# A change to a kernel

A Trainium2 kernel in raw Bass. Each change is traced through the code before it is run; then its result is given, and at the end why.

## The inputs

From the reference program:

~~~python
kernel_name = 'mk_conv_preact_d4_conv_nhwc64_99d737'
~~~

The reference program's inputs, by name, type and shape:

~~~text
x: float32 [4, 128, 64, 64]
L0_conv_W_in: float32 [256, 64]
L0_conv_conv_w: float32 [128, 4]
L0_conv_conv_b: float32 [128]
L0_conv_W_x: float32 [36, 128]
L0_conv_W_dt: float32 [128, 4]
L0_conv_b_dt: float32 [128]
L0_conv_A_log: float32 [128, 16]
L0_conv_Dp: float32 [128]
L0_conv_W_out: float32 [64, 128]
L1_conv_W_in: float32 [256, 64]
L1_conv_conv_w: float32 [128, 4]
L1_conv_conv_b: float32 [128]
L1_conv_W_x: float32 [36, 128]
L1_conv_W_dt: float32 [128, 4]
L1_conv_b_dt: float32 [128]
L1_conv_A_log: float32 [128, 16]
L1_conv_Dp: float32 [128]
L1_conv_W_out: float32 [64, 128]
L2_conv_conv_w: float32 [16, 128]
L2_conv_W1: float32 [3456, 3456]
L2_conv_b1: float32 [3456]
L2_conv_W2: float32 [3456, 3328]
L2_conv_b2: float32 [3328]
L2_conv_out_w: float32 [128, 13]
~~~

## The kernel

This version passes the check below. Parts that the changes do not touch are left out, as marked.

~~~python
import concourse.bass as bass
from concourse import mybir
from contextlib import ExitStack
fp32 = mybir.dt.float32
fp32r = mybir.dt.float32r
fp16 = mybir.dt.float16
bf16 = mybir.dt.bfloat16
ALU = mybir.AluOpType
ACT = mybir.ActivationFunctionType
AX = mybir.AxisListType
EXP_LN_TABLES = "natural_log_exp_and_others"
P = 128
B, T, N, F = 4, 128, 64, 64
PIX = N * F
G = F // 2
D = 128
S = 16
R = 4
TAPS = 4
BANK = 512
def wait(eng, sem, value):
    if isinstance(value, int) and value <= 0:
        return
    eng.wait_ge(sem, value)
# ... lines 25 to 32 left out
    def sb(self, name, shape, dt=fp32):
        return self.stack.enter_context(self.nc.sbuf_tensor(f"{self.tag}_{name}", shape, dt))
    def ps(self, name, shape, dt=fp32):
        return self.stack.enter_context(self.nc.psum_tensor(f"{self.tag}_{name}", shape, dt))
# ... lines 37 to 48 left out
            def _(sp):
                for s in self.taken:
                    sp.sem_clear(s)
        return self.stack.__exit__(*e)
def group_norm_stats(nc, sem, tag, X, C, scale_g, bias_g):
    with Memory(nc, tag) as m:
# ... lines 55 to 71 left out
        with nc.Block() as block:
# ... lines 73 to 108 left out
            def _(pe):
                pe.wait_ge(s_chain, 1)
                nc.tensor.matmul(mean_ps[:, 0:B * G], C["mean_of_pairs"][:, :], pair_sum[:, :],
                                 start=True, stop=True).then_inc(s_mean, 1)
                pe.wait_ge(s_chain, 6)
                nc.tensor.matmul(var_ps[:, 0:B * G], C["mean_of_sums"][:, :], spread[:, :],
                                 start=True, stop=True).then_inc(s_var, 1)
            @block.scalar
            def _(act):
                act.wait_ge(s_chain, 7)
                nc.scalar.activation(root[:, :], var[:, :], ACT.Sqrt).then_inc(s_root, 1)
def mamba_weights(nc, sem, tag, W, C, M):
    with Memory(nc, tag + "w") as m:
# ... lines 122 to 131 left out
        z_ps = m.ps("z_ps", [P, BANK])
        x_ps = m.ps("x_ps", [P, BANK])
# ... lines 134 to 138 left out
        s_turn = sem(f"{tag}_weights_transposed")
# ... lines 140 to 142 left out
        with nc.Block() as block:
            @block.sync
            def _(sp):
# ... lines 146 to 156 left out
            def _(act):
                act.wait_ge(s_load, 9 * 16)
                nc.scalar.activation(M["A"][:, :], M["A"][:, :], ACT.Exp).then_inc(s_exp, 1)
            @block.vector
            def _(dve):
                dve.wait_ge(s_load, 9 * 16)
                for k in range(TAPS):
                    back = TAPS - 1 - k
                    nc.vector.tensor_scalar(taps[:, back // 2, back % 2, :], w_in[:, 0, :], cw[:, k:k + 1], None,
                                            ALU.mult).then_inc(s_taps, 1)
                nc.vector.tensor_copy(taps[:, 2, 0, :], w_in[:, 1, :]).then_inc(s_taps, 1)
                nc.vector.tensor_scalar(M["neg_conv_b"][:, :], M["conv_b"][:, :], -1.0, None, ALU.mult)
                nc.vector.tensor_scalar(M["diag_Dp"][:, :], C["ident"][:, :], dp[:, 0:1], None, ALU.mult)
                dve.wait_ge(s_exp, 1)
                nc.vector.tensor_scalar(M["A"][:, :], M["A"][:, :], -1.0, None, ALU.mult)
# ... lines 172 to 180 stand in the diff
            @block.tensor
            def _(pe):
                pe.wait_ge(s_load, 9 * 16)
                pe.wait_ge(s_taps, TAPS + 1)
                ident = C["ident"]
                for k in range(2):
                    last = nc.tensor.transpose(tap_ps[:, k * D:(k + 1) * D],
                                               taps[:, k, :, :].rearrange("p c f -> p (c f)"), ident[:, :])
                last.then_inc(s_turn, 1)
                nc.tensor.transpose(z_ps[0:F, 0:D], taps[:, 2, 0, :], ident[:, :]).then_inc(s_turn, 1)
                nc.tensor.transpose(x_ps[:, 0:R + 2 * S], wx[:, :],
                                    ident[0:R + 2 * S, 0:R + 2 * S]).then_inc(s_turn, 1)
# ... lines 193 to 196 left out
def mamba_norm(nc, sem, tag, scale_g, bias_g, C, scale_c, bias_c):
    with Memory(nc, tag + "n") as m:
        rows = m.sb("rows", [1, 2, B, 2, F])
# ... lines 200 to 202 left out
        with nc.Block() as block:
            @block.vector
            def _(dve):
# ... lines 206 to 216 left out
            def _(pe):
                pe.wait_ge(s_rows, 8)
                for k in range(2):
                    for b in range(B):
                        nc.tensor.matmul(cols[:, k * B + b:k * B + b + 1],
                                         rows[0:1, k, b, :, :].rearrange("p c f -> p (c f)"),
                                         C["one"][0:1, 0:1], start=True, stop=True).then_inc(s_cols, 1)
CHUNK_N = 8
CHUNKS = B * N // CHUNK_N
# ... lines 226 to 543 stand in the diff
        def behind(c, par, s, lag):
# ... lines 545 to 557 stand in the diff
            act_unit(act, c, par, s)
            if prep:
# ... lines 560 to 607 stand in the diff
                for k in range(S):
                    act_prep(act, 0, 0, k)
                run(act, act_both)
            @block.vector
            def _(dve):
# ... lines 613 to 623 stand in the diff
                nc.gpsimd.memset(zero[:, :], 0.0).then_inc(s_edge, 1)
                for slot in range(DECAYS):
                    nc.gpsimd.memset(decay[:, slot, :].rearrange("p (q t) -> p q t", t=T)[:, :, 0:1],
                                     0.0).then_inc(s_zero, 1)
# ... lines 628 to 634 stand in the diff
ROWS = GRID * GRID * B
TOP = L // 10
OC = P // 10 + 1
HID = TOP * P + L
KT = HID // P
OUT = L * OC
WCOLS = 4 * BANK
WSLOTS = 4
ROWS_PER_BANK = 16
def top_blocks(nc, sem, tag, X, C, W, scale_g, bias_g):
    with Memory(nc, tag) as m:
# ... lines 646 to 659 left out
        xt = m.sb("xt", [P, 4, 2, P])
# ... lines 661 to 682 left out
        with Memory(nc, tag + "a") as a:
# ... lines 684 to 696 left out
            s_turn = sem(f"{tag}_choice_turned")
            s_pick = sem(f"{tag}_picker_ready")
            s_xt = sem(f"{tag}_block_turned")
# ... lines 700 to 703 left out
                def _(sp):
                    sp.dma_start(conv_w, W["conv_w"]).then_inc(s_load, 16)
                    sp.dma_start(out_w, W["out_w"]).then_inc(s_load, 16)
                    for i in range(WSLOTS):
                        load_tile(sp, i)
                @block.gpsimd
                def _(pool):
                    nc.gpsimd.memset(shift, 0.0).then_inc(s_clear, 1)
# ... lines 712 to 931 left out
    kept = {2: nc.dram_tensor(f"{tag}_kept2", (P, B * n2), fp32, kind="Internal").ap(),
            4: nc.dram_tensor(f"{tag}_kept4", (P, B * n4), fp32, kind="Internal").ap()}
# ... lines 934 to 937 left out
        for scale, n in ((4, n4), (2, n2)):
# ... lines 939 to 943 left out
        move(nc, sem, tag + "back", [(result[k][:, :, :].rearrange("p b n -> p (b n)"), kept[k]) for k in (2, 4)])
        for scale in (2, 4):
# ... lines 946 to 950 left out
        def _(sp):
            for dst, src in pairs:
                sp.dma_start(dst, src).then_inc(s, 16)
            sp.wait_ge(s, 16 * len(pairs))
def average(nc, sem, tag, X, pooled, scale_g, bias_g):
    with Memory(nc, tag + "v") as m:
        pair = m.sb("pair", [P, N * G])
# ... lines 958 to 985 left out
def attention(nc, sem, tag, C, n, small, full, small_out):
    W = min(BANK, n)
    NB = n // W
# ... lines 989 to 994 left out
    with Memory(nc, tag) as m:
# ... lines 996 to 1005 left out
        ident = m.sb("ident16", [P, P], fp16)
# ... lines 1007 to 1021 left out
        s_one = sem(f"{tag}_ones_set")
# ... lines 1023 to 1044 left out
        s_out = sem(f"{tag}_normalised")
        s_x = sem(f"{tag}_x_updated")
# ... lines 1047 to 1087 left out
            nc.tensor.transpose(t_ps[0:MT, 0:P], row_max[:, :], C["ident"][:, :]).then_inc(s_rt, 1)
# ... lines 1089 to 1147 left out
        def pe_sum(pe, block, par):
            wait(pe, s_log, block)
            if adders:
                wait(pe, s_add, (block + 1) * ADDS)
            for k in range(2):
                src = acc[k][:, par, :] if adders else e[:, k, :]
                last = nc.tensor.matmul(sum_ps[:, 0:W], ones[:, :], src, start=(k == 0), stop=(k == 1))
            last.then_inc(s_sum, 1)
# ... lines 1156 to 1207 left out
        SUM_AT, INVERSE_AT, OUT_AT, UPDATE_AT = 4, 5, 6, 7
# ... lines 1209 to 1249 left out
        with nc.Block() as block_:
            @block_.sync
            def _(sp):
                for b in range(B):
                    sp_close(sp, b)
# ... lines 1255 to 1270 left out
            def _(act):
                act.preload_act_table_set(EXP_LN_TABLES)
                act_close(act, 0)
                for b in range(B):
                    blocks(act, act_block, b)
                    act_inverse(act, (b + 1) * NB - 1, PAR)
                    if b + 1 < B:
                        act_close(act, b + 1)
            @block_.vector
            def _(dve):
                nc.vector.memset(ones[:, :], 1.0).then_inc(s_one, 1)
                nc.vector.memset(ones_row[:, :], 1.0).then_inc(s_one, 1)
                nc.vector.tensor_copy(ident[:, :], C["ident"][:, :]).then_inc(s_one, 1)
# ... lines 1284 to 1297 left out
            def _(pool):
                for b in range(B):
                    blocks(pool, pool_block, b)
                    pool_out(pool, b, NB - 1, (b + 1) * NB - 1, PAR)
def enlarge(nc, sem, tag, X, small, scale):
    w = N // scale
    half = scale // 2
    far = [(half - k - 0.5) / scale for k in range(half)]
    with Memory(nc, tag) as m:
        part = m.sb("part", [P, N * w])
# ... lines 1308 to 1310 left out
        with nc.Block() as block:
            @block.vector
            def _(dve):
# ... lines 1314 to 1327 left out
                for b in range(B):
                    src = small[:, b, :].rearrange("p (h w) -> p h w", w=w)
                    stretch(src, tall[:, :].rearrange("p (h s w) -> p h s w", s=scale, w=w),
                            part[:, 0:w * w].rearrange("p (h w) -> p h w", w=w))
                    stretch(tall[:, :].rearrange("p (h w) -> p w h", w=w),
                            wide[:, :].rearrange("p (h w s) -> p w s h", w=w, s=scale),
                            part[:, :].rearrange("p (h w) -> p w h", w=w))
                    xb = X[:, b * PIX:(b + 1) * PIX]
                    done(nc.vector.tensor_tensor(xb, xb, wide[:, :], ALU.add))
                    dve.wait_ge(s_step, n_step[0])
def constants(nc, sem, C, x, X):
# ... lines 1339 to 1369 stand in the diff
        @block.sync
        def _(sp):
            for b in range(B):
                sp.dma_start(out[b].rearrange("t n f -> t (n f)"), X[:, b * PIX:(b + 1) * PIX]).then_inc(s, 16)
            sp.wait_ge(s, B * 16)
def program(nc, ins, out):
    stack = ExitStack()
    with stack:
        def sem(name):
            return stack.enter_context(nc.semaphore(name))
        def sb(name, shape, dt=fp32):
            return stack.enter_context(nc.sbuf_tensor(name, shape, dt))
        X = sb("X", [P, B * PIX])
        C = {"ident": sb("ident", [P, P]), "mean_of_pairs": sb("mean_of_pairs", [P, P]),
             "mean_of_sums": sb("mean_of_sums", [P, P]), "one": sb("one", [P, P])}
# ... lines 1385 to 1397 stand in the diff
                    scale_c = lm.sb("scale_c", [P, CHUNKS])
                    bias_c = lm.sb("bias_c", [P, CHUNKS])
                    W = {k: ins[f"L{layer}_conv_{k}"] for k in
                         ("W_in", "conv_w", "conv_b", "W_x", "W_dt", "b_dt", "A_log", "Dp", "W_out")}
                    mamba_weights(nc, sem_l, tag, W, C, M)
                    group_norm_stats(nc, sem_l, tag + "g", X, C, scale_g, bias_g)
                    mamba_norm(nc, sem_l, tag, scale_g, bias_g, C, scale_c, bias_c)
                    mamba_layer(nc, sem_l, tag, X, C, M, scale_c, bias_c)
        group_norm_stats(nc, sem, "l2g", X, C, scale_g, bias_g)
        top_blocks(nc, sem, "l2", X, C, {k: ins[f"L2_conv_{k}"] for k in
                   ("conv_w", "W1", "b1", "W2", "b2", "out_w")}, scale_g, bias_g)
        group_norm_stats(nc, sem, "l3g", X, C, scale_g, bias_g)
# ... lines 1410 to 1424 left out
~~~

## The check

Each version is built for the chip and then run in the instruction-level simulator with its race detector on. The run must end, and the outputs must be finite and agree with the reference within bounds. A version can fail by a data race, a semaphore race, a deadlock, NaN or inf, wrong values, a read of memory that it has not written, or a refusal by the build. The simulator fills memory that was never written with NaN and refuses most reads of bytes that still belong to an earlier tile.

## Change 1, to the kernel above

~~~diff
--- before.py
+++ after.py
@@ -172,9 +172,11 @@
                 dve.wait_ge(s_turn, 5)
                 nc.vector.tensor_copy(wdt_t[:, :], dt_ps[0:R, 0:D]).then_inc(s_wdt, 1)
                 nc.vector.tensor_copy(M["w_u"][:, :], tap_ps[:, 0:2 * D])
-                nc.vector.tensor_copy(M["w_z"][:, :], z_ps[0:F, 0:D])
+                nc.vector.tensor_copy(M["w_z"][0:F, :], z_ps[0:F, 0:D])
+                nc.vector.memset(M["w_z"][F:P, :], 0.0)
                 for part in range(4):
-                    nc.vector.tensor_copy(M["w_bc"][:, part * 2 * S:(part + 1) * 2 * S], x_ps[:, R:R + 2 * S])
+                    nc.vector.tensor_copy(M["w_bc"][:, part * 2 * S:part * 2 * S + S], x_ps[:, R + part // 2 * S:R + part // 2 * S + S])
+                    nc.vector.tensor_copy(M["w_bc"][:, part * 2 * S + S:(part + 1) * 2 * S], x_ps[:, R:R + S])
                 nc.vector.tensor_copy(M["w_out"][:, :], out_ps[:, 0:F])
                 dve.wait_ge(s_fused, 1)
                 nc.vector.tensor_copy(M["w_dt"][:, :], f_ps[:, 0:D])
@@ -226,318 +228,276 @@
 COLS = CHUNK_N * F
 HALF = CHUNK_N // 2 * T
 TOK = 2 * HALF
-PARTS = 4 * 2 * S
-PREP_PE = ["turn"] + [f"{k}{h}" for h in range(2) for k in ("u", "z", "dt", "bc")]
-SHIFT = 5
+BLOCK = 2 * S
 LAG = 3
-DECAYS, DRIVES, STATES, C_ROWS, PRODUCTS = 2, 2, 2, 4, 4
-OUT_AT, ADD_AT = 12, 14
-PAIRED = (3, 15)
+PAIRS, DECAYS, STATES, C_ROWS = 2, 4, 4, 4
+C_AT = 2 * BLOCK
+GATE_AT, OUT_AT, ADD_AT = 2, 14, 15
+LOAD_AT, C_WRITE_AT = 8, 11
 def mamba_layer(nc, sem, tag, X, C, M, scale_c, bias_c):
+    c_dram = nc.dram_tensor(f"{tag}_c_rows", (2, S, TOK), fp32, kind="Internal").ap()
     with Memory(nc, tag) as m:
         xs = m.sb("xs", [P, CHUNK_N, 2, F])
-        xt = m.sb("xt", [P, 2, HALF])
-        zero = m.sb("zero", [P, CHUNK_N // 2])
-        u = m.sb("u", [P, 2, TOK])
+        xt = m.sb("xt", [P, TOK])
+        zero = m.sb("zero", [P, CHUNK_N])
+        u = m.sb("u", [P, TOK])
         dt = m.sb("dt", [P, 2, TOK])
         dtu = m.sb("dtu", [P, 2, TOK])
         sz = m.sb("sz", [P, 2, TOK])
-        bc = m.sb("bc", [PARTS, 2, TOK], bf16)
-        rest = m.sb("rest", [PARTS, HALF])
-        gu = m.sb("gu", [P, HALF])
-        gz = m.sb("gz", [P, HALF])
-        ed = m.sb("ed", [P, HALF])
-        pos = m.sb("pos", [P, HALF])
-        one_e = m.sb("one_e", [P, HALF])
-        ln_e = m.sb("ln_e", [P, HALF])
-        lost = m.sb("lost", [P, HALF])
+        bc = m.sb("bc", [P, 2, TOK], fp32r)
+        c_out = m.sb("c_out", [P, TOK])
+        gu = m.sb("gu", [P, TOK])
+        gz = m.sb("gz", [P, TOK])
+        ln_e = m.sb("ln_e", [P, TOK])
+        pos = m.sb("pos", [P, TOK])
         decay = m.sb("decay", [P, DECAYS, TOK])
-        drive = m.sb("drive", [P, DRIVES, TOK])
         state = m.sb("state", [P, STATES, TOK])
         c_row = m.sb("c_row", [P, C_ROWS, TOK])
-        hc = m.sb("hc", [P, PRODUCTS, TOK])
         yz = m.sb("yz", [P, TOK])
-        b_ps = [m.ps(f"b_ps{h}", [P, BANK]) for h in range(2)]
-        c_ps = [m.ps(f"c_ps{h}", [P, BANK]) for h in range(2)]
-        y_ps = [m.ps(f"y_ps{h}", [P, BANK]) for h in range(2)]
-        even_ps = m.ps("even_ps", [P, BANK])
-        odd_ps = m.ps("odd_ps", [P, BANK])
+        b_ps = [m.ps(f"b_ps{i}", [P, TOK]) for i in range(PAIRS)]
+        y_ps = m.ps("y_ps", [P, TOK])
+        prep_ps = m.ps("prep_ps", [P, TOK])
         s_xs = sem(f"{tag}_xs_loaded")
-        s_prep = sem(f"{tag}_prep_product")
+        s_turn = sem(f"{tag}_x_turned")
         s_edge = sem(f"{tag}_edges_cleared")
         s_xtr = sem(f"{tag}_xt_read_in")
         s_xt = sem(f"{tag}_xt_ready")
-        s_su = sem(f"{tag}_sigmoid_u")
-        s_sz = sem(f"{tag}_sigmoid_z")
+        s_pu = sem(f"{tag}_u_product")
+        s_gu = sem(f"{tag}_sigmoid_u")
         s_u = sem(f"{tag}_u_ready")
-        s_szr = sem(f"{tag}_silu_z_ready")
-        s_abs = sem(f"{tag}_dt_abs_relu_exp")
+        s_pbc = sem(f"{tag}_bc_product")
+        s_hi = sem(f"{tag}_bc_high")
+        s_cc = sem(f"{tag}_c_copied")
+        s_lo = sem(f"{tag}_bc_low")
+        s_cw = sem(f"{tag}_c_written")
+        s_pdt = sem(f"{tag}_dt_matmul")
+        s_pos = sem(f"{tag}_dt_relu")
+        s_abs = sem(f"{tag}_dt_abs_exp")
+        s_ln = sem(f"{tag}_ln_ready")
         s_one = sem(f"{tag}_one_plus_e")
-        s_ln = sem(f"{tag}_ln_ready")
         s_lost = sem(f"{tag}_lost_ready")
         s_log1p = sem(f"{tag}_log1p_ready")
         s_dt = sem(f"{tag}_dt_ready")
         s_dtu = sem(f"{tag}_dtu_ready")
-        s_hi = sem(f"{tag}_bc_high")
-        s_rest = sem(f"{tag}_bc_rest")
-        s_mid = sem(f"{tag}_bc_middle")
-        s_lo = sem(f"{tag}_bc_low")
+        s_pz = sem(f"{tag}_z_product")
+        s_gz = sem(f"{tag}_sigmoid_z")
+        s_sz = sem(f"{tag}_silu_z_ready")
         s_zero = sem(f"{tag}_starts_cleared")
         s_b = sem(f"{tag}_b_row")
-        s_c = sem(f"{tag}_c_row")
         s_decay = sem(f"{tag}_decay_ready")
         s_drive = sem(f"{tag}_drive_ready")
         s_scan = sem(f"{tag}_state_ready")
-        s_crow = sem(f"{tag}_c_copied")
+        s_crow = [sem(f"{tag}_c_row_loaded_{i}") for i in range(C_ROWS)]
         s_hc = sem(f"{tag}_hc_ready")
-        s_pair = sem(f"{tag}_pair_added")
         s_y = sem(f"{tag}_y_summed")
         s_yz = sem(f"{tag}_yz_ready")
         s_out = sem(f"{tag}_out_product")
         s_x = sem(f"{tag}_x_updated")
-        NPREP = len(PREP_PE)
         def half(h):
             return slice(h * HALF, (h + 1) * HALF)
-        def prep_at(c, name):
-            return c * NPREP + PREP_PE.index(name) + 1
-        def pairs_done(c, s):
-            return c * len(PAIRED) + PAIRED.index(s) + 1
-        def load_xs(sp, c):
-            wait(sp, s_prep, prep_at(c - 1, "turn"))
-            src = X[:, bass.ds(c * COLS, COLS)].rearrange("p (n f) -> p n f", f=F)
+        def load_xs(sp, n):
+            wait(sp, s_turn, n)
+            src = X[:, bass.ds(n * COLS, COLS)].rearrange("p (n f) -> p n f", f=F)
             sp.dma_start(xs[:, :, 0, :], src).then_inc(s_xs, 16)
             sp.dma_start(xs[1:P, :, 1, :], src[0:P - 1]).then_inc(s_xs, 16)
-        def pe_prep(pe, c, par, k):
-            ident = C["ident"]
+        def write_c(sp, n, par):
+            wait(sp, s_cc, n + 1)
+            sp.dma_start(c_dram[par], c_out[C_AT:C_AT + S, :]).then_inc(s_cw, 16)
+        def load_c(sp, c, par, s):
+            unit = c * S + s
+            if s == 0:
+                wait(sp, s_cw, 16 * (c + 1))
+            wait(sp, s_hc, unit + 1 - C_ROWS)
+            sp.dma_start(c_row[:, s % C_ROWS, :], c_dram[par, s].partition_broadcast(P)).then_inc(s_crow[s % C_ROWS], 16)
+        def pe_prep(pe, n, par, k):
             if k == 0:
-                wait(pe, s_xs, 32 * (c + 1))
-                wait(pe, s_rest, 2 * c)
-                wait(pe, s_x, c - 2)
-                for h, bank in enumerate((even_ps, odd_ps)):
-                    for j in range(CHUNK_N // 2):
-                        last = nc.tensor.transpose(bank[:, j * T:(j + 1) * T],
-                                                   xs[:, h * CHUNK_N // 2 + j, :, :].rearrange("p k f -> p (k f)"),
-                                                   ident[:, :])
-                last.then_inc(s_prep, 1)
-            for h in range(2):
-                at = k - SHIFT * h
-                if at == 1:
-                    if h == 0:
-                        wait(pe, s_xt, 2 * (c + 1))
-                    else:
-                        wait(pe, s_abs, 3 * (2 * c) + 2)
-                    src = xt[:, h, :].rearrange("p (j t) -> p j t", t=T)
-                    dst = odd_ps[:, :].rearrange("p (j t) -> p j t", t=T)
-                    for pair in range(2):
-                        back = 2 * pair
-                        last = nc.tensor.matmul(dst[:, :, back:T], M["w_u"][:, pair * D:(pair + 1) * D],
-                                                src[:, :, 0:T - back], start=(pair == 0), stop=(pair == 1))
-                    last.then_inc(s_prep, 1)
-                if at == 2:
-                    if h == 1:
-                        wait(pe, s_rest, 2 * c + 1)
-                    nc.tensor.matmul(even_ps[:, :], M["w_z"][:, :], xt[0:F, h, :],
-                                     start=True, stop=True).then_inc(s_prep, 1)
-                if at == 4:
-                    wait(pe, s_u, 2 * c + h + 1)
-                    nc.tensor.matmul(odd_ps[:, :], M["w_dt"][:, :], u[:, par, half(h)],
-                                     start=True, stop=True).then_inc(s_prep, 1)
-                if at == 5:
-                    wait(pe, s_szr, 2 * c + h + 1)
-                    nc.tensor.matmul(even_ps[:, :], M["w_bc"][:, :], u[:, par, half(h)],
-                                     start=True, stop=True).then_inc(s_prep, 1)
+                wait(pe, s_xs, 32 * (n + 1))
+                wait(pe, s_sz, n)
+                wait(pe, s_x, n - 2)
+                for j in range(CHUNK_N):
+                    last = nc.tensor.transpose(prep_ps[:, j * T:(j + 1) * T],
+                                               xs[:, j, :, :].rearrange("p k f -> p (k f)"), C["ident"][:, :])
+                last.then_inc(s_turn, 1)
+            if k in (1, 2):
+                h = k - 1
+                if h == 0:
+                    wait(pe, s_xt, n + 1)
+                src = xt[:, half(h)].rearrange("p (j t) -> p j t", t=T)
+                dst = prep_ps[:, half(h)].rearrange("p (j t) -> p j t", t=T)
+                for pair in range(2):
+                    back = 2 * pair
+                    last = nc.tensor.matmul(dst[:, :, back:T], M["w_u"][:, pair * D:(pair + 1) * D],
+                                            src[:, :, 0:T - back], start=(pair == 0), stop=(pair == 1))
+                if h == 1:
+                    last.then_inc(s_pu, 1)
+            if k == 5:
+                wait(pe, s_u, n + 1)
+                for h in range(2):
+                    last = nc.tensor.matmul(prep_ps[:, half(h)], M["w_bc"][:, :], u[:, half(h)], start=True, stop=True)
+                last.then_inc(s_pbc, 1)
+            if k == 7:
+                wait(pe, s_cc, n + 1)
+                wait(pe, s_lo, n + 1)
+                for h in range(2):
+                    last = nc.tensor.matmul(prep_ps[:, half(h)], M["w_dt"][:, :], u[:, half(h)], start=True, stop=True)
+                last.then_inc(s_pdt, 1)
+            if k == 10:
+                wait(pe, s_lost, n + 1)
+                for h in range(2):
+                    last = nc.tensor.matmul(prep_ps[:, half(h)], M["w_z"][:, :], xt[:, half(h)], start=True, stop=True)
+                last.then_inc(s_pz, 1)
         def pe_rows(pe, c, par, s):
             unit = c * S + s
             if s == 0:
-                wait(pe, s_lo, 2 * (c + 1))
+                wait(pe, s_lo, c + 1)
+            wait(pe, s_scan, unit + 1 - PAIRS)
             for h in range(2):
-                wait(pe, s_drive, 2 * unit + h - 1)
-                nc.tensor.matmul(b_ps[h][:, :], C["pick"][:, s * P:(s + 1) * P], bc[:, par, half(h)],
-                                 start=True, stop=True).then_inc(s_b, 1)
-            for h in range(2):
-                wait(pe, s_crow, 2 * unit + h - 1)
-                nc.tensor.matmul(c_ps[h][:, :], C["pick"][:, (S + s) * P:(S + s + 1) * P], bc[:, par, half(h)],
-                                 start=True, stop=True).then_inc(s_c, 1)
+                last = nc.tensor.matmul(b_ps[s % PAIRS][:, half(h)], C["pick"][:, s * P:(s + 1) * P],
+                                        bc[:, par, half(h)], start=True, stop=True)
+            last.then_inc(s_b, 1)
         def pe_sum(pe, c, par, s):
             unit = c * S + s
             if s == 0:
-                wait(pe, s_yz, 2 * c)
+                wait(pe, s_yz, c)
                 for h in range(2):
-                    nc.tensor.matmul(y_ps[h][:, :], M["diag_Dp"][:, :], u[:, par, half(h)], start=True, stop=False)
-            if s + 1 in PAIRED:
-                return
-            if s in PAIRED:
-                wait(pe, s_pair, pairs_done(c, s))
-            else:
-                wait(pe, s_hc, unit + 1)
+                    nc.tensor.matmul(y_ps[:, half(h)], M["diag_Dp"][:, :], u[:, half(h)], start=True, stop=False)
+            wait(pe, s_hc, unit + 1)
             for h in range(2):
-                nc.tensor.matmul(y_ps[h][:, :], C["ident"][:, :], hc[:, s % PRODUCTS, half(h)], start=False,
-                                 stop=(s == S - 1)).then_inc(s_y, 3 if s in PAIRED and h else 1)
+                last = nc.tensor.matmul(y_ps[:, half(h)], C["ident"][:, :], state[:, s % STATES, half(h)], start=False,
+                                        stop=(s == S - 1))
+            last.then_inc(s_y, 1)
         def pe_out(pe, c, prep):
-            wait(pe, s_yz, 2 * (c + 1))
+            wait(pe, s_yz, c + 1)
             if prep:
-                wait(pe, s_abs, 3 * 2 * (c + 3) - 1)
+                wait(pe, s_sz, c + 3)
             else:
                 wait(pe, s_x, c)
             for n in range(CHUNK_N):
-                last = nc.tensor.matmul(odd_ps[:, n * F:(n + 1) * F], yz[:, n * T:(n + 1) * T],
+                last = nc.tensor.matmul(prep_ps[:, n * F:(n + 1) * F], yz[:, n * T:(n + 1) * T],
                                         M["w_out"][:, :], start=True, stop=True)
             last.then_inc(s_out, 1)
-        def act_prep(act, c, par, k):
-            if k == 0:
-                wait(act, s_prep, prep_at(c, "turn"))
-                wait(act, s_prep, prep_at(c - 1, "z1"))
-                wait(act, s_edge, 2)
-                for h, bank in enumerate((even_ps, odd_ps)):
-                    nc.scalar.activation(xt[:, h, :], bank[:, :], ACT.Identity, scale=scale_c[:, bass.ds(c, 1)],
-                                         bias=bias_c[:, bass.ds(c, 1)]).then_inc(s_xtr, 1)
-                for h in range(2):
-                    wait(act, s_xtr, 2 * c + h + 1)
-                    first = xt[F:P, h, :].rearrange("p (j t) -> p j t", t=T)[:, :, 0]
-                    nc.scalar.activation(first, zero[F:P, :], ACT.Copy).then_inc(s_xt, 1)
-            for h in range(2):
-                n = 2 * c + h
-                at = k - SHIFT * h
-                if at == 2:
-                    wait(act, s_prep, prep_at(c, f"u{h}"))
-                    wait(act, s_u, n)
-                    nc.scalar.activation(gu[:, :], odd_ps[:, :], ACT.Exp, scale=-1.0,
-                                         bias=M["neg_conv_b"][:, 0:1]).then_inc(s_su, 1)
-                    wait(act, s_su, 3 * n + 1)
-                    nc.scalar.activation(gu[:, :], gu[:, :], ACT.Ln, bias=1.0).then_inc(s_su, 1)
-                if at == 3:
-                    wait(act, s_prep, prep_at(c, f"z{h}"))
-                    wait(act, s_szr, n)
-                    nc.scalar.activation(gz[:, :], even_ps[:, :], ACT.Exp, scale=-1.0).then_inc(s_sz, 1)
-                    wait(act, s_su, 3 * n + 2)
-                    nc.scalar.activation(gu[:, :], gu[:, :], ACT.Exp, scale=-1.0).then_inc(s_su, 1)
-                if at == 4:
-                    wait(act, s_sz, 3 * n + 1)
-                    nc.scalar.activation(gz[:, :], gz[:, :], ACT.Ln, bias=1.0).then_inc(s_sz, 1)
-                    wait(act, s_sz, 3 * n + 2)
-                    nc.scalar.activation(gz[:, :], gz[:, :], ACT.Exp, scale=-1.0).then_inc(s_sz, 1)
-                if at == 5:
-                    wait(act, s_prep, prep_at(c, f"dt{h}"))
-                    wait(act, s_lost, n)
-                    nc.scalar.activation(ed[:, :], odd_ps[:, :], ACT.Abs, bias=M["b_dt"][:, 0:1]).then_inc(s_abs, 1)
-                    wait(act, s_dt, n)
-                    nc.scalar.activation(pos[:, :], odd_ps[:, :], ACT.Relu, bias=M["b_dt"][:, 0:1]).then_inc(s_abs, 1)
-                if at == 6:
-                    wait(act, s_abs, 3 * n + 1)
-                    nc.scalar.activation(ed[:, :], ed[:, :], ACT.Exp, scale=-1.0).then_inc(s_abs, 1)
-                    wait(act, s_prep, prep_at(c, f"bc{h}"))
-                    if h == 0:
-                        wait(act, s_c, 2 * S * (c - 1))
-                    nc.scalar.activation(bc[:, par, half(h)], even_ps[:, :], ACT.Copy).then_inc(s_hi, 1)
-                if at == 7:
-                    wait(act, s_one, n + 1)
-                    wait(act, s_log1p, n)
-                    nc.scalar.activation(ln_e[:, :], one_e[:, :], ACT.Ln).then_inc(s_ln, 1)
-                if at == 8:
-                    wait(act, s_rest, n + 1)
-                    wait(act, s_hi, n + 1)
-                    nc.scalar.activation(bc[4 * S:, par, half(h)], rest[4 * S:, :], ACT.Copy).then_inc(s_mid, 1)
+        def act_prep(act, n, par, k):
+            if k == 1:
+                wait(act, s_turn, n + 1)
+                wait(act, s_pz, n)
+                if is_first(n):
+                    wait(act, s_edge, 2)
+                nc.scalar.activation(xt[:, :], prep_ps[:, :], ACT.Identity, scale=scale_c[:, bass.ds(n, 1)],
+                                     bias=bias_c[:, bass.ds(n, 1)]).then_inc(s_xtr, 1)
+                wait(act, s_xtr, n + 1)
+                first = xt[F:P, :].rearrange("p (j t) -> p j t", t=T)[:, :, 0]
+                nc.scalar.activation(first, zero[F:P, :], ACT.Copy).then_inc(s_xt, 1)
+            if k == 3:
+                wait(act, s_pu, n + 1)
+                wait(act, s_log1p, n)
+                nc.scalar.activation(gu[:, :], prep_ps[:, :], ACT.Exp, scale=-1.0,
+                                     bias=M["neg_conv_b"][:, 0:1]).then_inc(s_gu, 1)
+                wait(act, s_gu, 3 * n + 1)
+                nc.scalar.activation(gu[:, :], gu[:, :], ACT.Ln, bias=1.0).then_inc(s_gu, 1)
+            if k == 4:
+                wait(act, s_gu, 3 * n + 2)
+                nc.scalar.activation(gu[:, :], gu[:, :], ACT.Exp, scale=-1.0).then_inc(s_gu, 1)
+            if k == 6:
+                wait(act, s_pbc, n + 1)
+                wait(act, s_b, S * (n - 1))
+                nc.scalar.activation(bc[:, par, :], prep_ps[:, :], ACT.Copy).then_inc(s_hi, 1)
+                wait(act, s_cw, 16 * n)
+                nc.scalar.activation(c_out[C_AT:C_AT + BLOCK, :], prep_ps[C_AT:C_AT + BLOCK, :],
+                                     ACT.Copy).then_inc(s_cc, 1)
+            if k == 8:
+                wait(act, s_pdt, n + 1)
+                wait(act, s_dt, n)
+                nc.scalar.activation(pos[:, :], prep_ps[:, :], ACT.Relu, bias=M["b_dt"][:, 0:1]).then_inc(s_pos, 1)
+                wait(act, s_pos, n + 1)
+                nc.scalar.activation(prep_ps[:, :], prep_ps[:, :], ACT.Abs, bias=M["b_dt"][:, 0:1]).then_inc(s_abs, 1)
+                wait(act, s_abs, 2 * n + 1)
+                nc.scalar.activation(prep_ps[:, :], prep_ps[:, :], ACT.Exp, scale=-1.0).then_inc(s_abs, 1)
+            if k == 9:
+                wait(act, s_abs, 2 * n + 2)
+                nc.scalar.activation(ln_e[:, :], prep_ps[:, :], ACT.Ln, bias=1.0).then_inc(s_ln, 1)
+            if k == 11:
+                wait(act, s_pz, n + 1)
+                wait(act, s_sz, n)
+                nc.scalar.activation(gz[:, :], prep_ps[:, :], ACT.Exp, scale=-1.0).then_inc(s_gz, 1)
+                wait(act, s_gz, 3 * n + 1)
+                nc.scalar.activation(gz[:, :], gz[:, :], ACT.Ln, bias=1.0).then_inc(s_gz, 1)
+            if k == 12:
+                wait(act, s_gz, 3 * n + 2)
+                nc.scalar.activation(gz[:, :], gz[:, :], ACT.Exp, scale=-1.0).then_inc(s_gz, 1)
         def act_unit(act, c, par, s):
             unit = c * S + s
             if s == 0:
-                wait(act, s_dt, 2 * (c + 1))
-                wait(act, s_zero, 2)
+                wait(act, s_dt, c + 1)
+                if is_first(c):
+                    wait(act, s_zero, DECAYS)
             wait(act, s_scan, unit + 1 - DECAYS)
             seq = lambda a: a.rearrange("p (q t) -> p q t", t=T)[:, :, 1:T]
             nc.scalar.activation(seq(decay[:, s % DECAYS, :]), seq(dt[:, par, :]), ACT.Exp,
                                  scale=M["A"][:, s:s + 1]).then_inc(s_decay, 1)
-            for h in range(2):
-                wait(act, s_c, 2 * unit + h + 1)
-                if h == 0:
-                    wait(act, s_hc, unit + 1 - C_ROWS)
-                nc.scalar.activation(c_row[:, s % C_ROWS, half(h)], c_ps[h][:, :], ACT.Copy).then_inc(s_crow, 1)
-        def dve_prep(dve, c, par, k):
-            for h in range(2):
-                n = 2 * c + h
-                at = k - SHIFT * h
-                if at == 3:
-                    wait(dve, s_su, 3 * n + 3)
-                    if h == 0:
-                        wait(dve, s_y, 2 * (S * (c - 2) + 1))
-                        wait(dve, s_dtu, 2 * (c - 1))
-                    nc.vector.scalar_tensor_tensor(u[:, par, half(h)], odd_ps[:, :], M["conv_b"][:, 0:1],
-                                                   gu[:, :], ALU.add, ALU.mult).then_inc(s_u, 1)
-                if at == 4:
-                    wait(dve, s_sz, 3 * n + 3)
-                    if h == 0:
-                        wait(dve, s_yz, 2 * (c - 1))
-                    nc.vector.tensor_tensor(sz[:, par, half(h)], even_ps[:, :], gz[:, :], ALU.mult).then_inc(s_szr, 1)
-                if at == 6:
-                    wait(dve, s_abs, 3 * n + 3)
-                    wait(dve, s_ln, n)
-                    wait(dve, s_lost, n)
-                    nc.vector.tensor_scalar(one_e[:, :], ed[:, :], 1.0, None, ALU.add).then_inc(s_one, 1)
-                    wait(dve, s_hi, n + 1)
-                    wait(dve, s_lo, n)
-                    nc.vector.tensor_tensor(rest[4 * S:, :], even_ps[4 * S:, :],
-                                            bc[4 * S:, par, half(h)], ALU.subtract).then_inc(s_rest, 1)
-                    wait(dve, s_one, n + 1)
-                    wait(dve, s_log1p, n)
-                    nc.vector.scalar_tensor_tensor(lost[:, :], one_e[:, :], -1.0, ed[:, :],
-                                                   ALU.add, ALU.subtract).then_inc(s_lost, 1)
-                if at == 8:
-                    wait(dve, s_mid, n + 1)
-                    nc.vector.tensor_tensor(bc[6 * S:, par, half(h)], rest[6 * S:, :],
-                                            bc[6 * S:, par, half(h)], ALU.subtract).then_inc(s_lo, 1)
+        def dve_prep(dve, n, par, k):
+            if k == 4:
+                wait(dve, s_gu, 3 * n + 3)
+                wait(dve, s_y, S * (n - 1) + 1)
+                wait(dve, s_dtu, n)
+                nc.vector.scalar_tensor_tensor(u[:, :], prep_ps[:, :], M["conv_b"][:, 0:1],
+                                               gu[:, :], ALU.add, ALU.mult).then_inc(s_u, 1)
+            if k == 7:
+                wait(dve, s_cc, n + 1)
+                wait(dve, s_hi, n + 1)
+                nc.vector.tensor_tensor(bc[BLOCK:2 * BLOCK, par, :], prep_ps[BLOCK:2 * BLOCK, :],
+                                        bc[BLOCK:2 * BLOCK, par, :], ALU.subtract).then_inc(s_lo, 1)
+            if k == 9:
+                wait(dve, s_ln, n + 1)
+                nc.vector.tensor_scalar(gu[:, :], prep_ps[:, :], 1.0, None, ALU.add).then_inc(s_one, 1)
+            if k == 10:
+                wait(dve, s_one, n + 1)
+                nc.vector.scalar_tensor_tensor(gu[:, :], gu[:, :], -1.0, prep_ps[:, :],
+                                               ALU.add, ALU.subtract).then_inc(s_lost, 1)
+            if k == 13:
+                wait(dve, s_gz, 3 * n + 3)
+                nc.vector.tensor_tensor(sz[:, par, :], prep_ps[:, :], gz[:, :], ALU.mult).then_inc(s_sz, 1)
         def dve_drive(dve, c, par, s):
             unit = c * S + s
             if s == 0:
-                wait(dve, s_dtu, 2 * (c + 1))
-            wait(dve, s_scan, unit + 1 - DRIVES)
-            for h in range(2):
-                wait(dve, s_b, 2 * unit + h + 1)
-                nc.vector.tensor_tensor(drive[:, s % DRIVES, half(h)], dtu[:, par, half(h)], b_ps[h][:, :],
-                                        ALU.mult).then_inc(s_drive, 1)
+                wait(dve, s_dtu, c + 1)
+            wait(dve, s_b, unit + 1)
+            nc.vector.tensor_tensor(b_ps[s % PAIRS][:, :], dtu[:, par, :], b_ps[s % PAIRS][:, :],
+                                    ALU.mult).then_inc(s_drive, 1)
         def dve_scan(dve, c, par, s):
             unit = c * S + s
             wait(dve, s_decay, unit + 1)
-            wait(dve, s_drive, 2 * unit + 2)
-            wait(dve, s_hc, unit + 1 - STATES)
-            nc.vector.tensor_tensor_scan(state[:, s % STATES, :], decay[:, s % DECAYS, :], drive[:, s % DRIVES, :], 0.0,
+            wait(dve, s_drive, unit + 1)
+            wait(dve, s_y, unit + 1 - STATES)
+            nc.vector.tensor_tensor_scan(state[:, s % STATES, :], decay[:, s % DECAYS, :], b_ps[s % PAIRS][:, :], 0.0,
                                          ALU.mult, ALU.add).then_inc(s_scan, 1)
-        def dve_pair(dve, c, s):
-            wait(dve, s_hc, c * S + s + 1)
-            nc.vector.tensor_tensor(hc[:, s % PRODUCTS, :], hc[:, (s - 1) % PRODUCTS, :], hc[:, s % PRODUCTS, :],
-                                    ALU.add).then_inc(s_pair, 1)
         def dve_gate(dve, c, par):
-            for h in range(2):
-                wait(dve, s_y, 2 * S * c + 2 * (S - 1) + h + 1)
-                wait(dve, s_out, c)
-                nc.vector.tensor_tensor(yz[:, half(h)], sz[:, par, half(h)], y_ps[h][:, :],
-                                        ALU.mult).then_inc(s_yz, 1)
+            wait(dve, s_y, S * (c + 1))
+            wait(dve, s_out, c)
+            nc.vector.tensor_tensor(yz[:, :], sz[:, par, :], y_ps[:, :], ALU.mult).then_inc(s_yz, 1)
         def dve_add(dve, c):
             wait(dve, s_out, c + 1)
-            nc.vector.tensor_tensor(X[:, bass.ds(c * COLS, COLS)], X[:, bass.ds(c * COLS, COLS)], odd_ps[:, :],
+            nc.vector.tensor_tensor(X[:, bass.ds(c * COLS, COLS)], X[:, bass.ds(c * COLS, COLS)], prep_ps[:, 0:COLS],
                                     ALU.add).then_inc(s_x, 1)
-        def pool_prep(pool, c, par, k):
-            for h in range(2):
-                n = 2 * c + h
-                at = k - SHIFT * h
-                if at == 8:
-                    wait(pool, s_ln, n + 1)
-                    wait(pool, s_lost, n + 1)
-                    nc.gpsimd.tensor_tensor(ln_e[:, :], ln_e[:, :], lost[:, :], ALU.subtract).then_inc(s_log1p, 1)
-                    wait(pool, s_log1p, n + 1)
-                    if h == 0:
-                        wait(pool, s_decay, S * (c - 1))
-                        wait(pool, s_drive, 2 * S * (c - 1))
-                    nc.gpsimd.tensor_tensor(dt[:, par, half(h)], ln_e[:, :], pos[:, :], ALU.add).then_inc(s_dt, 1)
-                if at == 9:
-                    wait(pool, s_dt, n + 1)
-                    wait(pool, s_u, n + 1)
-                    nc.gpsimd.tensor_tensor(dtu[:, par, half(h)], dt[:, par, half(h)], u[:, par, half(h)],
-                                            ALU.mult).then_inc(s_dtu, 1)
+        def pool_prep(pool, n, par, k):
+            if k == 11:
+                wait(pool, s_ln, n + 1)
+                wait(pool, s_lost, n + 1)
+                nc.gpsimd.tensor_tensor(ln_e[:, :], ln_e[:, :], gu[:, :], ALU.subtract).then_inc(s_log1p, 1)
+            if k == 12:
+                wait(pool, s_log1p, n + 1)
+                wait(pool, s_pos, n + 1)
+                wait(pool, s_decay, S * (n - 1))
+                nc.gpsimd.tensor_tensor(dt[:, par, :], ln_e[:, :], pos[:, :], ALU.add).then_inc(s_dt, 1)
+            if k == 13:
+                wait(pool, s_dt, n + 1)
+                wait(pool, s_u, n + 1)
+                wait(pool, s_drive, S * (n - 1))
+                nc.gpsimd.tensor_tensor(dtu[:, par, :], dt[:, par, :], u[:, :], ALU.mult).then_inc(s_dtu, 1)
         def pool_product(pool, c, par, s):
             unit = c * S + s
             wait(pool, s_scan, unit + 1)
-            wait(pool, s_crow, 2 * unit + 2)
-            wait(pool, s_y, 2 * (unit + 1 - PRODUCTS))
-            nc.gpsimd.tensor_tensor(hc[:, s % PRODUCTS, :], state[:, s % STATES, :], c_row[:, s % C_ROWS, :],
+            wait(pool, s_crow[s % C_ROWS], 16 * (c * S // C_ROWS + s // C_ROWS + 1))
+            nc.gpsimd.tensor_tensor(state[:, s % STATES, :], state[:, s % STATES, :], c_row[:, s % C_ROWS, :],
                                     ALU.mult).then_inc(s_hc, 1)
         def is_first(c):
             return isinstance(c, int) and c == 0
@@ -545,13 +505,19 @@
             if s >= lag:
                 return c, par, s - lag
             return None if is_first(c) else (c - 1, 1 - par, S + s - lag)
+        def sp_unit(sp, c, par, s, prep):
+            load_c(sp, c, par, s)
+            if s == LOAD_AT and prep and not (isinstance(c, int) and c + 2 >= CHUNKS):
+                load_xs(sp, c + 2)
+            if s == C_WRITE_AT and prep:
+                write_c(sp, c + 1, 1 - par)
         def pe_unit(pe, c, par, s, prep):
             pe_rows(pe, c, par, s)
-            if prep:
-                pe_prep(pe, c + 1, 1 - par, s)
             late = behind(c, par, s, LAG)
             if late:
                 pe_sum(pe, *late)
+            if prep:
+                pe_prep(pe, c + 1, 1 - par, s)
             if s == OUT_AT and not is_first(c):
                 pe_out(pe, c - 1, prep)
         def act_both(act, c, par, s, prep):
@@ -560,48 +526,53 @@
                 act_prep(act, c + 1, 1 - par, s)
         def dve_unit(dve, c, par, s, prep):
             dve_drive(dve, c, par, s)
-            dve_scan(dve, c, par, s)
-            pair = behind(c, par, s, 2)
-            if pair and pair[2] in PAIRED:
-                dve_pair(dve, pair[0], pair[2])
-            if s == LAG - 1 and not is_first(c):
+            if s == GATE_AT and not is_first(c):
                 dve_gate(dve, c - 1, 1 - par)
             if prep:
                 dve_prep(dve, c + 1, 1 - par, s)
             if s == ADD_AT and not is_first(c):
                 dve_add(dve, c - 1)
+            dve_scan(dve, c, par, s)
         def pool_unit(pool, c, par, s, prep):
-            if prep:
-                pool_prep(pool, c + 1, 1 - par, s)
             late = behind(c, par, s, 1)
             if late:
                 pool_product(pool, *late)
+            if prep:
+                pool_prep(pool, c + 1, 1 - par, s)
+        FIRST, LAST = 3, CHUNKS - 1
         def run(eng, unit_step):
             def chunk(c, par, prep=True):
                 for s in range(S):
                     unit_step(eng, c, par, s, prep)
-            chunk(0, 0)
-            with eng.Fori(0, (CHUNKS - 2) // 2) as i:
-                chunk(2 * i + 1, 1)
-                chunk(2 * i + 2, 0)
-            chunk(CHUNKS - 1, 1, False)
-        last = CHUNKS - 1
+            for c in range(FIRST):
+                chunk(c, c % 2)
+            with eng.Fori(0, (CHUNKS - 2 - FIRST) // 2) as i:
+                chunk(2 * i + FIRST, FIRST % 2)
+                chunk(2 * i + FIRST + 1, 1 - FIRST % 2)
+            chunk(LAST - 1, 1 - LAST % 2)
+            chunk(LAST, LAST % 2, False)
         with nc.Block() as block:
             @block.sync
             def _(sp):
                 sp.wait_ge(s_edge, 1)
                 load_xs(sp, 0)
-                with sp.Fori(0, CHUNKS - 1) as i:
-                    load_xs(sp, i + 1)
+                load_xs(sp, 1)
+                write_c(sp, 0, 0)
+                for c in range(CHUNKS):
+                    for k in range(S):
+                        sp_unit(sp, c, c % 2, k, c < LAST)
                 sp.wait_ge(s_xs, 32 * CHUNKS)
+                sp.wait_ge(s_cw, 16 * CHUNKS)
+                for i in range(C_ROWS):
+                    sp.wait_ge(s_crow[i], 16 * CHUNKS * S // C_ROWS)
             @block.tensor
             def _(pe):
                 for k in range(S):
                     pe_prep(pe, 0, 0, k)
                 run(pe, pe_unit)
                 for s in range(S - LAG, S):
-                    pe_sum(pe, last, 1, s)
-                pe_out(pe, last, False)
+                    pe_sum(pe, LAST, LAST % 2, s)
+                pe_out(pe, LAST, False)
             @block.scalar
             def _(act):
                 act.preload_act_table_set(EXP_LN_TABLES)
@@ -613,11 +584,8 @@
                 for k in range(S):
                     dve_prep(dve, 0, 0, k)
                 run(dve, dve_unit)
-                for s in (S - 2, S - 1):
-                    if s in PAIRED:
-                        dve_pair(dve, last, s)
-                dve_gate(dve, last, 1)
-                dve_add(dve, last)
+                dve_gate(dve, LAST, LAST % 2)
+                dve_add(dve, LAST)
             @block.gpsimd
             def _(pool):
                 nc.gpsimd.memset(xs[0:1, :, 1, :], 0.0).then_inc(s_edge, 1)
@@ -628,7 +596,7 @@
                 for k in range(S):
                     pool_prep(pool, 0, 0, k)
                 run(pool, pool_unit)
-                pool_product(pool, last, 1, S - 1)
+                pool_product(pool, LAST, LAST % 2, S - 1)
 GRID = 4
 SIDE = N // GRID
 L = SIDE * SIDE
@@ -1339,31 +1307,35 @@
     s_set = sem("constants_set")
     s_done = sem("constants_done")
     s_x = sem("x_loaded")
-    with nc.Block() as block:
-        @block.sync
-        def _(sp):
-            for b in range(B):
-                sp.dma_start(X[:, b * PIX:(b + 1) * PIX], x[b].rearrange("t n f -> t (n f)")).then_inc(s_x, 16)
-            sp.wait_ge(s_x, B * 16)
-        @block.vector
-        def _(dve):
-            nc.vector.memset(C["mean_of_pairs"][:, :], 1.0 / (2 * P))
-            nc.vector.memset(C["mean_of_sums"][:, :], 1.0 / (P * 2 * N))
-            nc.vector.memset(C["one"][:, :], 1.0)
-        @block.gpsimd
-        def _(pool):
-            nc.gpsimd.memset(C["ident"][:, :], 0.0).then_inc(s_set, 1)
-            nc.gpsimd.memset(C["pick"][:, :], 0.0).then_inc(s_set, 1)
-            pool.wait_ge(s_set, 2)
-            nc.gpsimd.affine_select(out=C["ident"][:, :], in_=C["ident"][:, :], compare_op=ALU.not_equal, fill=1.0,
-                                    base=0, pattern=[[-1, P]], channel_multiplier=1).then_inc(s_done, 1)
-            rows = C["pick"][:, :].rearrange("k (s m) -> k s m", m=P)
-            for at, part in enumerate((0, 2, 3)):
-                if at:
-                    pool.wait_ge(s_done, at + 1)
-                nc.gpsimd.affine_select(out=rows, in_=rows, compare_op=ALU.not_equal, fill=1.0,
-                                        base=-2 * S * part, pattern=[[-1, 2 * S], [0, P]],
-                                        channel_multiplier=1).then_inc(s_done, 1)
+    with Memory(nc, "constants") as m:
+        pick = m.sb("pick", [P, S * P])
+        with nc.Block() as block:
+            @block.sync
+            def _(sp):
+                for b in range(B):
+                    sp.dma_start(X[:, b * PIX:(b + 1) * PIX], x[b].rearrange("t n f -> t (n f)")).then_inc(s_x, 16)
+                sp.wait_ge(s_x, B * 16)
+            @block.vector
+            def _(dve):
+                nc.vector.memset(C["mean_of_pairs"][:, :], 1.0 / (2 * P))
+                nc.vector.memset(C["mean_of_sums"][:, :], 1.0 / (P * 2 * N))
+                nc.vector.memset(C["one"][:, :], 1.0)
+                dve.wait_ge(s_done, 3)
+                nc.vector.tensor_copy(C["pick"][:, :], pick[:, :])
+            @block.gpsimd
+            def _(pool):
+                nc.gpsimd.memset(C["ident"][:, :], 0.0).then_inc(s_set, 1)
+                nc.gpsimd.memset(pick[:, :], 0.0).then_inc(s_set, 1)
+                pool.wait_ge(s_set, 2)
+                nc.gpsimd.affine_select(out=C["ident"][:, :], in_=C["ident"][:, :], compare_op=ALU.not_equal, fill=1.0,
+                                        base=0, pattern=[[-1, P]], channel_multiplier=1).then_inc(s_done, 1)
+                rows = pick[:, :].rearrange("k (s m) -> k s m", m=P)
+                for part in range(2):
+                    if part:
+                        pool.wait_ge(s_done, part + 1)
+                    nc.gpsimd.affine_select(out=rows, in_=rows, compare_op=ALU.not_equal, fill=1.0,
+                                            base=-BLOCK * part, pattern=[[-1, S], [0, P]],
+                                            channel_multiplier=1).then_inc(s_done, 1)
 def store_x(nc, sem, X, out):
     s = sem("x_stored")
     with nc.Block() as block:
@@ -1385,13 +1357,13 @@
         scale_g = sb("scale_g", [P, B * G])
         bias_g = sb("bias_g", [P, B * G])
         with Memory(nc, "mamba") as m:
-            C["pick"] = m.sb("pick", [PARTS, 2 * S * P], bf16)
+            C["pick"] = m.sb("pick", [P, S * P], fp32r)
             constants(nc, sem, C, ins["x"], X)
             for layer in range(2):
                 tag = f"l{layer}"
                 with Memory(nc, tag + "m") as lm, Semaphores(nc) as sem_l:
-                    M = {"w_u": lm.sb("w_u", [P, 2 * D]), "w_z": lm.sb("w_z", [F, D]), "w_dt": lm.sb("w_dt", [P, D]),
-                         "w_bc": lm.sb("w_bc", [P, PARTS]), "w_out": lm.sb("w_out", [P, F]),
+                    M = {"w_u": lm.sb("w_u", [P, 2 * D]), "w_z": lm.sb("w_z", [P, D]), "w_dt": lm.sb("w_dt", [P, D]),
+                         "w_bc": lm.sb("w_bc", [P, 4 * BLOCK]), "w_out": lm.sb("w_out", [P, F]),
                          "diag_Dp": lm.sb("diag_Dp", [P, D]), "A": lm.sb("A", [P, S]),
                          "conv_b": lm.sb("conv_b", [P, 1]), "neg_conv_b": lm.sb("neg_conv_b", [P, 1]),
                          "b_dt": lm.sb("b_dt", [P, 1])}
~~~

### Trace

1. Hunks in order.
- Hunk 1 (`mamba_weights`): `w_z` rows F:P are zeroed; `w_bc` columns become B,B | B,B | C,B | C,B in blocks of 16.
- Hunk 2 (`mamba_layer`): single-buffered `u`, `xt`, `c_out`; `bc` in fp32r; PSUM `b_ps` x2, `y_ps`, `prep_ps`, each [128, 1024]; a DRAM buffer `c_dram`; four `s_crow` semaphores; new prep steps k=0..13.
- Hunks 3 and 4: `sp_unit`, new unit order, new `run` with `FIRST, LAST = 3, CHUNKS - 1`, SP fully unrolled.
- Hunks 5 and 6: tail calls use `LAST`.
- Hunk 7: `pick` is built in fp32 and then copied to fp32r.
- Hunk 8: shapes of `pick`, `w_z`, `w_bc`.

2. Weights. Does `w_bc` agree with `pick`? Output rows 0..15 and 32..47 carry B, and rows 64..79 carry C. `base=-BLOCK * part, pattern=[[-1, S], [0, P]]` puts ones at k = s and k = 32 + s, so each B row is high plus low. Rows that are not picked are finite and multiplied by zero. `c_out[C_AT:C_AT + S, :]` is rows 64..79, which is C. `w_z` rows 64..127 are zero against a full `xt`, so z is unchanged. `dve.wait_ge(s_done, 3)` covers one ident select and two pick selects. These agree.

3. Space. Each PSUM tensor is 1024 fp32 = 4 KiB = 2 banks, and there are 4 of them, so 8 banks exactly, with none over. The layer's SBUF tiles come to about 116 KiB, `X` to 64 KiB, `pick` to 8 KiB, and the small ones to well under 10 KiB. That is about 195 KiB against roughly 208 KiB usable, so it fits.

4. Operands. `dve_drive` has one SBUF and one PSUM input; the scan reads `decay` in SBUF and `b_ps` in PSUM. The Trainium skill allows a VectorE instruction at most one tensor input from PSUM, which holds here. PSUM writes by ACT and DVE are fp32. Pool touches only `ln_e`, `gu`, `pos`, `dt`, `dtu`, `u`, `state`, `c_row`, all SBUF. Each matmul writes 512 columns within one bank.

5. `prep_ps` hand-over for one n. Turn waits `s_sz` n and `s_x` n-2; ACT reads it at k=1; PE u-matmuls wait `s_xt`; ACT and DVE read; bc waits `s_u`; dt waits `s_cc` and `s_lo`; z waits `s_lost`; out waits `wait(pe, s_sz, c + 3)`. With chunk c the out argument is c-1, hence sz of n=c+1, the tile just prepared. The next turn, n=c+2, waits `s_x` at c, which is add(c-1). Every owner change has a wait.

6. `u` single-buffered: could DVE overwrite it before the D product of chunk c? `wait(dve, s_y, S * (n - 1) + 1)` with n=c+1 demands 16c+1, which only follows `pe_sum(c, 0)`, after the `diag_Dp` matmuls on the same PE queue. `wait(dve, s_dtu, n)` covers Pool's read. Not a race.

7. C rows through DRAM. `write_c` for c+1 is issued at s=11 of chunk c, after SP has waited `s_hc` to 16c+8, so all of chunk c-1's loads from the same parity have landed and been used. `load_c` at s=0 waits `s_cw` 16(c+1). Each row slot has its own semaphore, at most one load in flight, since slot reuse waits the product four units back. Pool's target `16 * (c * S // C_ROWS + s // C_ROWS + 1)` is 16(4c + s//4 + 1), which matches.

8. Step order within a middle chunk. DVE k=4 needs the `pe_sum(c, 0)` of PE step 3; PE k=5 needs DVE 4; ACT 6 needs PE 5; DVE 7 needs ACT 6 and precedes scan 7; PE 7 needs DVE 7, while `rows(7)` and sum 4 come earlier on PE; scan 8 needs sum 4. PE 10 needs DVE 10, ACT 11 needs PE 10, DVE 13 needs ACT 12, PE out at 14 needs DVE 13, DVE add at 15 needs PE 14. No cycle while every chunk runs.

9. Does every chunk run? `CHUNKS = B * N // CHUNK_N` = 4·64/8 = 32, `LAST` = 31. `for c in range(FIRST)` runs chunks 0, 1, 2. `eng.Fori(0, (CHUNKS - 2 - FIRST) // 2)` has (32-2-3)//2 = 27//2 = 13 trips. Trip i runs `2 * i + FIRST` and `2 * i + FIRST + 1`: trip 0 is 3 and 4; trip 6 is 15 and 16; trip 12 is 27 and 28. Next comes `chunk(LAST - 1, 1 - LAST % 2)`, which is chunk 30 at parity 0, then 31 at parity 1. Chunk 29 is executed by none of the four engines. From 3 to 29 are 27 chunks, an odd count for a loop of pairs. The parity shows it too: chunk 28 has parity 0 and chunk 30 follows with parity 0. The former `(CHUNKS - 2) // 2` = 15 trips covered 1..30 exactly.

10. Consequence, with values after chunk 28, which prepared n=29.
- `s_lo` stands at 30, `s_dt` at 30, `s_dtu` at 30, `s_scan` at 29·16 = 464.
- PE in chunk 30, s=0: `wait(pe, s_lo, c + 1)` asks for 31. The only further increment of `s_lo` is DVE's `dve_prep` k=7 in chunk 30.
- DVE at s=0: `wait(dve, s_dtu, c + 1)` asks for 31. The next `s_dtu` comes from Pool's k=13 in chunk 30.
- Pool at s=0: `behind(30, 0, 0, 1)` gives unit (29, 15), so `wait(pool, s_scan, unit + 1)` asks for 480 against 464, and scans come only from DVE.
- ACT at s=0: `wait(act, s_dt, c + 1)` asks for 31, which only Pool can give.
Each of the four waits on another that is itself stopped.

11. SP does not rescue it. Its unrolled loop includes chunk 29: the rows for s=0..3 load after hc of chunk 28, then `wait(sp, s_hc, unit + 1 - C_ROWS)` at s=4 asks for 465 and `s_hc` cannot pass 464. SP increments none of the semaphores in step 10. The stall does not depend on timing.

12. Weighing. Hand-overs, operands and space checked above hold for the chunks that run, so nothing earlier was found. The skipped chunk 29 stops all five engines in the first layer on every schedule, before any output is stored, so wrong values are never reached. The forecast is a hang at the entry to chunk 30.

Verdict before the run: it deadlocks (chance of passing: 3 in 100).

### Result

The version deadlocked.

~~~text
DeadlockException: Deadlock detected!
simulate(): machine quiescent with 5 timeline(s) still parked — deadlock:
  Core 0: DVE waits for PL, PL waits for DVE.
  The program has branches, so an instruction said to be still to come may never run.
  Core 0: DVE is stuck at I-3860 (EventSemaphore, just before kernel.py:464): l0_dtu_ready (Sem137) is 30 and must be >= 31. PL I-4571 (TensorTensor, kernel.py:495) would add 1, but comes 33 instructions after I-4520, where PL is stuck.
  Core 0: PL is stuck at I-4520 (EventSemaphore, just before kernel.py:500): l0_state_ready (Sem145) is 464 and must be >= 480. DVE I-3865 (TensorScalarPtr, kernel.py:471) would add 1, but comes 3 instructions after I-3860, where DVE is stuck; 31 more instructions would add to it.
  Core 0: PE is stuck at I-2323 (EventSemaphore, just before kernel.py:355): l0_bc_low (Sem127) is 30 and must be >= 31. DVE I-3913 (TensorTensor, kernel.py:447) would add 1, but comes 28 instructions after I-3860, where DVE is stuck.
  Core 0: SP is stuck at I-1437 (DMACopy, kernel.py:311): l0_hc_ready (Sem150) is 463 and must be >= 464. PL I-4521 (TensorTensor, kernel.py:500) would add 1, but comes 1 instruction after I-4520, where PL is stuck; 32 more instructions would add to it.
  Core 0: ACT is stuck at I-3064 (EventSemaphore, just before kernel.py:435): l0_dt_ready (Sem136) is 30 and must be >= 31. PL I-4564 (TensorTensor, kernel.py:490) would add 1, but comes 29 instructions after I-4520, where PL is stuck.
~~~

## Trying a fix

Trace steps 9 and 10 found it: `l0_dtu_ready`, `l0_dt_ready` and `l0_bc_low` at 30 of 31 and `l0_state_ready` at 464 of 480 are skipped chunk 29. SP stops one unit before step 11's estimate: product (28, 15) never ran, leaving `l0_hc_ready` 463 of 464.

~~~diff
--- before.py
+++ after.py
@@ -540,5 +540,5 @@
             if prep:
                 pool_prep(pool, c + 1, 1 - par, s)
-        FIRST, LAST = 3, CHUNKS - 1
+        FIRST, LAST = 2, CHUNKS - 1
         def run(eng, unit_step):
             def chunk(c, par, prep=True):
~~~

With `FIRST` at 2 the loop makes (32 - 2 - 2) // 2 = 14 trips over chunks 2 to 29, with parities 0 and 1; chunks 30 and 31 follow at 0 and 1. Loop-borne waits stay positive at c = 2, for example `s_x` at n - 2 = 1. The remaining risk is a fault the hang hid: the last two chunks, the layer's tail, or the fp32r values against the reference. Nothing read in the printed code points to one. Chance of passing: 88 in 100.

The patched version passed the check.

The pass confirms that chunks 2 to 29 in the loop, then 30 and 31, leave no stall, and that the hang hid no fault the check can find; the patched version was not run on a chip. The patch cures the fault. It gives up only the peeling of chunk 2.

## Why change 1 failed

The deciding rule comes from the code: a wait that counts an increment of a chunk that neither a trip nor a peeled call runs falls short, and here the next increments stand behind waits that are stopped too; a floored half of an odd count drops one chunk without a word. Before the change one chunk was peeled at each end, so 30 chunks were left for the pairs, an even count. The same waits would hang a chip (not run).

The trace in hindsight. The forecast was right, and by the real cause: step 9 counted the trips, and step 10 gave the counts that the message has for DVE, PL, PE and ACT.

Step 11 is false in "the rows for s=0..3 load after hc of chunk 28" and in placing SP's stop at s=4: rows 0 to 2 load, `s_hc` stays at 463, and SP stops at s=3, where it asks for 464.

Step 4 is false in "Each matmul writes 512 columns": in `pe_out` each writes 64, and the second u product writes 4·126 = 504. "Pool touches only" also omits its memsets of `xs`, `zero` and `decay`.

The trace named no second fault. The patched version's pass agrees with step 8's finding of no cycle when every chunk runs.

To carry over. When peeled iterations are added around a loop that runs chunks in pairs, list the chunk numbers of the first trip, the last trip and each tail call: a floored odd count drops a chunk, and the semaphore waits that count on it fall short.
